# A change to a kernel

A Trainium2 kernel in raw Bass. Each change is traced through the code before it is run; then its result is given, and at the end why.

## The inputs

From the reference program:

~~~python
kernel_name = 'mk_decoder_preln_d2_seqx_r8_0beab3'
~~~

The reference program's inputs, by name, type and shape:

~~~text
x: float32 [4, 256, 256]
ctx_2048: float32 [4, 256, 256]
L0_attn_weight_qkv: float32 [384, 256]
L0_attn_weight_proj: float32 [256, 256]
L0_ffn_w1: float32 [1024, 256]
L0_ffn_w2: float32 [256, 1024]
L1_attn_W_dq: float32 [256, 64]
L1_attn_W_uq: float32 [64, 256]
L1_attn_q_ln_g: float32 [64]
L1_attn_q_ln_b: float32 [64]
L1_attn_W_dkv: float32 [256, 64]
L1_attn_W_ukv: float32 [64, 512]
L1_attn_kv_ln_g: float32 [64]
L1_attn_kv_ln_b: float32 [64]
L1_attn_W_o: float32 [256, 256]
L1_xattn_Wq: float32 [256, 256]
L1_xattn_bq: float32 [256]
L1_xattn_Wkv: float32 [256, 512]
L1_xattn_bkv: float32 [512]
L1_xattn_Wp: float32 [256, 256]
L1_xattn_bp: float32 [256]
L1_ffn_w_cls: float32 [64, 256]
L1_ffn_bias: float32 [64]
L1_ffn_w_gate_up: float32 [32, 256, 256]
L1_ffn_w_down: float32 [32, 128, 256]
~~~

## The kernel

This version passes the check below. Parts that the changes do not touch are left out, as marked.

~~~python
import concourse.bass as bass
from concourse import mybir
from contextlib import ExitStack
F32 = mybir.dt.float32
BF16 = mybir.dt.bfloat16
I16 = mybir.dt.int16
U32 = mybir.dt.uint32
ALU = mybir.AluOpType
ACT = mybir.ActivationFunctionType
AX = mybir.AxisListType
P = 128
NB, SEQ, D = 4, 256, 256
NT = NB * SEQ // P
KD = D // P
H, HD = 16, 16
FF = 1024
KF = FF // P
LOW = 64
NE, NROUTE, TOPK, CAP = 32, 64, 8, 128
SLOTS = NE * CAP
ROUND = 12582912.0
NEG = -1.0e30
YGN = 8
LN255 = 5.541263545158426
EPS = 1e-5
PARITY_ORDER = [0, 2, 4, 6, 1, 3, 5, 7]
IN_ORDER = list(range(NT))
def decoder_kernel(nc, x_in, ctx_in, ctxT_in, wqkvT_in, wprojT_in, w1T_in, w2T_in, wdq_in, wuq_in, qg_in, qb_in,
# ... lines 29 to 31 left out
    with es:
        def sb(name, shape, dt=F32):
            return es.enter_context(nc.sbuf_tensor(name, shape, dt))
        def sem(name):
            return es.enter_context(nc.semaphore(name))
        slot_rows = nc.dram_tensor("slot_rows", [SLOTS, D], F32, kind="Internal").ap()
        y_rows = nc.dram_tensor("y_rows", [SLOTS + P, D], F32, kind="Internal").ap()
        ps = es.enter_context(nc.psum_tensor("ps", [P, 8, 512], F32))
        X = sb("X", [P, NT, D])
        XN = sb("XN", [P, NT, D])
        XT = sb("XT", [P, KD, NT * P])
        AT = sb("AT", [P, NT, D])
# ... lines 44 to 53 left out
        zeros = sb("zeros", [P, 4 * D])
# ... lines 55 to 73 left out
        A = sb("A", [P, 16384])
# ... lines 75 to 83 left out
        CN = A[:, 14464:15488].rearrange("p (t c) -> p t c", t=NT)
        CNT = XN[:, 0:4, :].rearrange("p t c -> p (t c)")
        QT5 = A[:, 0:8192].bitcast(BF16).rearrange("p (h c) -> p h c", h=H)
        KT5 = A[:, 8192:16384].bitcast(BF16).rearrange("p (h c) -> p h c", h=H)
        WG = A[:, 0:4096].rearrange("p (s k c) -> p s k c", s=8, k=KD)
        WD = A[:, 4096:6144].rearrange("p (s c) -> p s c", s=8)
        XE = A[:, 6144:7168].rearrange("p (s c) -> p s c", s=4)
        XET = A[:, 7168:7680].rearrange("p (s k c) -> p s k c", s=2, k=KD)
        SG = A[:, 7680:7936].rearrange("p (s c) -> p s c", s=2)
        HE = A[:, 7936:8192].rearrange("p (s c) -> p s c", s=2)
        YE = A[:, 8192:9216].rearrange("p (s c) -> p s c", s=4)
        YG = A[:, 9216:9216 + YGN * D].rearrange("p (s c) -> p s c", s=YGN)
        w1t = sb("w1t", [P, KD, FF], BF16)
        w2t = sb("w2t", [P, KF, D], BF16)
        SC = sb("SC", [P, 8, 4, H])
# ... lines 99 to 112 left out
        QX = sb("QX", [P, NT, D], BF16)
        QXT = A[:, 4096:4352].bitcast(BF16).rearrange("p (s k c) -> p s k c", s=2, k=KD)
# ... lines 115 to 118 left out
        QH = A[:, 2048:3072].bitcast(BF16).rearrange("p (s c) -> p s c", s=2)
        QHT = A[:, 3072:4096].bitcast(BF16).rearrange("p (s k c) -> p s k c", s=2, k=KF)
# ... lines 121 to 126 left out
        KV = sb("KV", [P, NT, 2 * D])
# ... lines 128 to 137 left out
        VI = sb("VI", [P, NT, D], BF16)
        sq5 = sb("sq5", [P, NT, H])
        rq5 = sb("rq5", [P, NT, H])
        QI = QX
        QI3 = kpart
        kv_flat = KV[:, :, :].rearrange("p t c -> p (t c)")
# ... lines 144 to 150 left out
        L6, BI6, RP6, MK6 = (ctx_sb[:, 2 * i:2 * i + 2, :].rearrange("p a (t e) -> p (a t) e", e=NROUTE) for i in range(4))
        s6 = sb("s6", [P, 6, NT])
        top6 = sb("top6", [P, NT, 8])
        mr6 = sb("mr6", [P, NT, NE], BF16)
        cum6 = sb("cum6", [P, NT, NE], BF16)
        lower = sb("lower", [P, P], BF16)
        onesb = sb("onesb", [P, P], BF16)
        base6 = sb("base6", [P, NE])
        va6 = sb("va6", [P, NT, NE])
        key6 = sb("key6", [P, NT, NE])
        keys6 = sb("keys6", [P, NT, 8])
        idxf = sb("idxf", [P, NT, 8])
        idx_put = sb("idx_put", [P, NT * 8], U32)
        idx_get = sb("idx_get", [P, NT * 8], U32)
        eq6 = AT[:, :, :].rearrange("p t (k e) -> p t k e", e=NE)
        wk6 = sb("wk6", [P, NT, 8])
        names = """x_loaded w0_loaded ctx_loaded w_loaded w1_loaded w2_loaded low_loaded zero_rows
            const_ready zeros_ready pads_ready rstd_e rstd_ready stats_ready aggr_ready xn_ready x_ready tp_psum tp_ready
            qkv_psum qkv_ready prod0_ready prod1_ready step1 exp1_ready at_ready proj_psum
            kv_psum kv_copied kv_ready kscale_ready kq_step vmax_ready vmaxT_psum vscale_ready vrow_psum vrow_ready vint_ready
# ... lines 171 to 174 left out
            s4_psum max4_ready sub4_ready exp4_ready p4T_psum p4T_ready o4_psum r4_ready o4_ready
            q5_psum uq5_ready q5_step q5i_ready q5T_psum q5T_ready k5T_psum k5T_ready pad5_ready xbias_ready
            s5_psum max5_ready bias5_ready exp5_ready pi5_ready p5T_psum p5Te_ready p5To_ready p5V_done o5_psum r5_ready o5_ready out5_ready
            lg_psum step6 exp6_ready cnt6_ready pos6_psum idx_ready rows_put
            xeT_psum xeT_ready gu_psum silu_ready he_ready ye_psum ye_ready out_stored""".split()
        S = {n: sem(n) for n in names}
        xe_loaded = [sem(f"xe_loaded{i}") for i in range(4)]
        wg_loaded = [sem(f"wg_loaded{i}") for i in range(8)]
        ye_stored = [sem(f"ye_stored{i}") for i in range(4)]
        yg_loaded = [sem(f"yg_loaded{i}") for i in range(YGN)]
        block = es.enter_context(nc.Block())
        def row(ap):
            return ap.partition_broadcast(P)
        U4 = NB * H // 2
        SUB_READY, P_READY = 10, 13
        STEPS, LAG5 = 2 * NT, 5
        def wait_pos(eng, semaphore, count):
            if not isinstance(count, int) or count > 0:
                eng.wait_ge(semaphore, count)
        def qkv_heads(t, lo, n):
            return qkv[:, t, :].rearrange("p (g c) -> p g c", g=4)[:, :, lo:lo + n]
# ... lines 196 to 210 left out
        def _(sp):
            sp.dma_start(X[:, :, :], x_in.rearrange("b (j p) d -> p (b j) d", p=P)).then_inc(S["x_loaded"], 16)
            sp.dma_start(wqkvT[:, :, :], wqkvT_in.rearrange("(k p) c -> p k c", p=P)).then_inc(S["w0_loaded"], 16)
            sp.dma_start(wprojT[:, :, :], wprojT_in.rearrange("(k p) c -> p k c", p=P)).then_inc(S["w0_loaded"], 16)
            sp.dma_start(ctxT[:, :, :], ctxT_in.rearrange("(k p) c -> p k c", p=P)).then_inc(S["ctx_loaded"], 16)
            sp.dma_start(wkv5[:, :, :], wkv_in.rearrange("(k p) c -> p k c", p=P)).then_inc(S["ctx_loaded"], 16)
            sp.dma_start(bkvr[:, :], row(bkv_in)).then_inc(S["ctx_loaded"], 16)
            sp.dma_start(ctx_sb[:, :, :], ctx_in.rearrange("b (j p) d -> p (b j) d", p=P)).then_inc(S["ctx_loaded"], 16)
            sp.dma_start(w1stage, w1T_in.rearrange("(k p) c -> p k c", p=P)).then_inc(S["w1_loaded"], 16)
            sp.dma_start(w2stage, w2T_in.rearrange("(k p) c -> p k c", p=P)).then_inc(S["w2_loaded"], 16)
            sp.dma_start(wdown2[:, :, 0:LOW], wdq_in.rearrange("(k p) c -> p k c", p=P)).then_inc(S["low_loaded"], 16)
            sp.dma_start(wdown2[:, :, LOW:2 * LOW], wdkv_in.rearrange("(k p) c -> p k c", p=P)).then_inc(S["low_loaded"], 16)
            sp.wait_ge(S["pads_ready"], 3)
            sp.dma_start(wupq[0:LOW, :, :, 0:HD].rearrange("p g r c -> p (g r) c"), wuq_in.rearrange("l (h c) -> l h c", c=HD)).then_inc(S["low_loaded"], 16)
            sp.dma_start(wupk[LOW:P, :, :, 0:HD].rearrange("p g r c -> p (g r) c"), wukv_in[:, 0:D].rearrange("l (h c) -> l h c", c=HD)).then_inc(S["low_loaded"], 16)
            sp.dma_start(wuv[LOW:P, :], wukv_in[:, D:2 * D]).then_inc(S["low_loaded"], 16)
            for dst, src in ((lng[0:LOW, :], qg_in), (lng[LOW:P, :], kvg_in), (lnb[0:LOW, :], qb_in), (lnb[LOW:P, :], kvb_in)):
                sp.dma_start(dst, src.rearrange("(p a) -> p a", a=1)).then_inc(S["low_loaded"], 16)
            for dst, src in ((woT, woT_in), (wq5, wq_in), (wp5, wp_in), (wclsT, wclsT_in)):
                sp.dma_start(dst[:, :, :], src.rearrange("(k p) c -> p k c", p=P)).then_inc(S["w_loaded"], 16)
            for dst, src in ((bqr, bq_in), (bpr, bp_in), (rbias, rbias_in)):
                sp.dma_start(dst[:, :], row(src)).then_inc(S["w_loaded"], 16)
            sp.wait_ge(S["zeros_ready"], 1)
            if stages >= 6:
                for c in range(SLOTS // (4 * P)):
                    sp.dma_start(slot_rows[c * 4 * P:(c + 1) * 4 * P, :].rearrange("(p a) d -> p (a d)", a=4), zeros[:, :]).then_inc(S["zero_rows"], 16)
                sp.dma_start(y_rows[SLOTS:SLOTS + P, :], zeros[:, 0:D]).then_inc(S["zero_rows"], 16)
                def load_weights(e):
                    sp.dma_start(WG[:, e % 8, :, :], wgu_in[e, :, :].rearrange("(k p) c -> p k c", p=P)).then_inc(wg_loaded[e % 8], 16)
                    sp.dma_start(WD[:, e % 8, :], wdown_in[e, :, :]).then_inc(wg_loaded[e % 8], 16)
                def load_rows(e):
                    sp.dma_start(XE[:, e % 4, :], slot_rows[e * CAP:(e + 1) * CAP, :]).then_inc(xe_loaded[e % 4], 16)
                sp.wait_ge(S["o5_psum"], H)
                for e in range(8):
                    load_weights(e)
                sp.wait_ge(S["rows_put"], 16 * NT * TOPK)
                for e in range(4):
                    load_rows(e)
                for e in range(NE):
                    if e + 4 < NE:
                        sp.wait_ge(S["xeT_psum"], e + 1)
                        load_rows(e + 4)
                    sp.wait_ge(S["ye_ready"], e + 1)
                    sp.dma_start(y_rows[e * CAP:(e + 1) * CAP, :], YE[:, e % 4, :]).then_inc(ye_stored[e % 4], 16)
                    if e + 8 < NE:
                        load_weights(e + 8)
            out_v = out.rearrange("b (j p) d -> p (b j) d", p=P)
            if stages < 6:
                sp.wait_ge(S["x_ready"], 8 * stages)
                sp.dma_start(out_v, X[:, :, :]).then_inc(S["out_stored"], 16)
                sp.wait_ge(S["out_stored"], 16)
            else:
                for t in range(NT):
                    sp.wait_ge(S["x_ready"], 8 * 5 + TOPK * (t + 1))
                    sp.dma_start(out_v[:, t, :], X[:, t, :]).then_inc(S["out_stored"], 16)
                sp.wait_ge(S["out_stored"], 16 * NT)
        @block.gpsimd
        def _(pool):
            g = nc.gpsimd
            g.memset(identf[:, :], 0.0).then_inc(S["const_ready"], 1)
            g.memset(identb[:, :], 0.0).then_inc(S["const_ready"], 1)
            g.memset(neghalf[:, :], -0.5).then_inc(S["const_ready"], 1)
            g.memset(onesf[:, :], 1.0).then_inc(S["const_ready"], 1)
            g.memset(causal[:, :], 0.0).then_inc(S["const_ready"], 1)
            g.memset(lower[:, :], 1.0).then_inc(S["const_ready"], 1)
            g.memset(onesb[:, :], 1.0).then_inc(S["const_ready"], 1)
            pool.wait_ge(S["const_ready"], 7)
            for m in (identf, identb):
                g.affine_select(out=m[:, :], in_=m[:, :], compare_op=ALU.not_equal, fill=1.0, base=0,
                                pattern=[[-1, P]], channel_multiplier=1).then_inc(S["const_ready"], 1)
            g.affine_select(out=causal[:, :], in_=causal[:, :], compare_op=ALU.is_ge, fill=NEG, base=0,
                            pattern=[[-1, P]], channel_multiplier=1).then_inc(S["const_ready"], 1)
            g.affine_select(out=lower[:, :], in_=lower[:, :], compare_op=ALU.is_gt, fill=0.0, base=0,
                            pattern=[[1, P]], channel_multiplier=-1).then_inc(S["const_ready"], 1)
            g.iota(base6[:, :], pattern=[[-CAP, NE]], base=2 * SLOTS, channel_multiplier=0,
                   allow_small_or_imprecise_dtypes=True).then_inc(S["const_ready"], 1)
            g.memset(roundc[:, 0:1], ROUND).then_inc(S["const_ready"], 1)
            g.memset(roundc[:, 1:2], -ROUND).then_inc(S["const_ready"], 1)
            g.memset(SC[:, :, :, :], NEG).then_inc(S["const_ready"], 1)
            for pad in (wupq[:, :, :, :], wupk[:, :, :, :], wuv[:, :]):
                g.memset(pad, 0.0).then_inc(S["pads_ready"], 1)
            g.memset(zeros[:, :], 0.0).then_inc(S["zeros_ready"], 1)
            def norm_rstd(n):
                for s in range(2):
                    tiles = slice(s, NT, 2) if n == 1 else slice(4 * s, 4 * s + 4)
                    pool.wait_ge(S["aggr_ready"], n * NT + 4 * (s + 1))
                    g.tensor_scalar(veps[:, tiles], mv[:, tiles, 1], EPS, None, ALU.add).then_inc(S["rstd_e"], 1)
                    pool.wait_ge(S["rstd_e"], 2 * n + s + 1)
                    g.tensor_tensor(rstd[:, tiles], veps[:, tiles], neghalf[:, 0:4], ALU.pow).then_inc(S["rstd_ready"], 1)
# ... lines 300 to 356 left out
            for t in range(NT if stages >= 5 else 0):
                pool.wait_ge(S["xn_ready"], 4 * NT + t + 1)
                g.tensor_tensor(X[:, t, :], X[:, t, :], bpr[:, :], ALU.add).then_inc(S["xbias_ready"], 1)
            if stages >= 5:
                pool.wait_ge(S["proj_psum"], 2 * NT)
                g.memset(A[:, 0:8192], 0.0).then_inc(S["pad5_ready"], 2)
                g.memset(A[:, 8192:16384], 0.0).then_inc(S["pad5_ready"], 2)
            if stages >= 6:
                norm_rstd(5)
                pool.wait_ge(S["idx_ready"], 1)
                pool.wait_ge(S["zero_rows"], 16 * (SLOTS // (4 * P) + 1))
                for j in range(NT * TOPK):
                    g.indirect_dma_start(out=slot_rows, out_offset=bass.IndirectOffsetOnAxis(ap=idx_put[:, j:j + 1], axis=0),
                                         in_=XN[:, j // TOPK, :], in_offset=None, bounds_check=SLOTS - 1,
                                         oob_is_err=False).then_inc(S["rows_put"], 16)
                for i in range(4):
                    pool.wait_ge(ye_stored[i], 16 * (NE // 4))
                for j in range(NT * TOPK):
                    if j >= YGN:
                        pool.wait_ge(S["x_ready"], 8 * 5 + j - YGN + 1)
                    g.indirect_dma_start(out=YG[:, j % YGN, :], out_offset=None, in_=y_rows[:, :],
                                         in_offset=bass.IndirectOffsetOnAxis(ap=idx_get[:, j:j + 1], axis=0),
                                         bounds_check=SLOTS + P - 1, oob_is_err=False).then_inc(yg_loaded[j % YGN], 16)
        @block.scalar
        def _(act):
            a = nc.scalar
            def copy_T(m, s, t):
                act.wait_ge(S["tp_psum"], m * NT + s + 1)
                a.activation(XT[:, :, t * P:(t + 1) * P], ps[:, s % 2, 0:D].rearrange("p (k c) -> p k c", k=KD), ACT.Copy).then_inc(S["tp_ready"], 1)
# ... lines 386 to 496 left out
            if stages >= 6:
# ... lines 498 to 501 left out
                for s in range(NE + 1):
# ... lines 503 to 507 left out
                    if s >= 1:
                        e = s - 1
                        act.wait_ge(S["gu_psum"], e + 1)
                        if e >= 2:
                            act.wait_ge(S["he_ready"], e - 1)
                        a.activation(SG[:, e % 2, :], ps[:, 2 + e % 2, 0:CAP], ACT.Silu).then_inc(S["silu_ready"], 1)
        @block.tensor
        def _(pe):
            T = nc.tensor
            pe.wait_ge(S["const_ready"], 15)
            def to_T(m, s, src, ready, count):
                c = m * NT + s + 1
                pe.wait_ge(ready, count)
                if c > 2:
                    pe.wait_ge(S["tp_ready"], c - 2)
                for k in range(KD):
                    last = T.transpose(ps[:, s % 2, k * P:(k + 1) * P], src[:, k * P:(k + 1) * P], identf[:, :])
                last.then_inc(S["tp_psum"], 1)
# ... lines 526 to 748 left out
                def transposes(n, b, buf, ready, count):
                    pe.wait_ge(S["pi5_ready"], n + 1)
                    wait_pos(pe, S[ready], count)
                    for k in range(8):
                        done = T.transpose(ps[:, 4 + b, k * 64:(k + 1) * 64].bitcast(BF16), PI5[:, buf, k * P:(k + 1) * P], identb[:, :])
                    done.then_inc(S["p5T_psum"], 1)
# ... lines 755 to 766 left out
                pe.sem_inc(S["o5_psum"], H)
# ... lines 768 to 772 left out
            if stages >= 6:
                for s in range(NT + 1):
                    if s < NT:
                        to_T(6, s, XN[:, s, :], S["xn_ready"], 5 * NT + s + 1)
                    if s >= 1:
# ... lines 778 to 781 left out
                        for k in range(KD):
                            last = T.matmul(ps[:, 2, t * NROUTE:(t + 1) * NROUTE], XT[:, k, t * P:(t + 1) * P], wclsT[:, k, :], start=(k == 0), stop=(k == KD - 1))
                last.then_inc(S["lg_psum"], 1)
                pe.wait_ge(S["cnt6_ready"], 1)
                T.matmul(ps[:, 3, 0:NT * NE], lower[:, :], mr6[:, :, :].rearrange("p t e -> p (t e)"), start=True, stop=False)
                T.matmul(ps[:, 3, 0:NT * NE], onesb[:, :], cum6[:, :, :].rearrange("p t e -> p (t e)"), start=False, stop=True).then_inc(S["pos6_psum"], 1)
                pe.wait_ge(S["idx_ready"], 1)
                for s in range(NE + 2):
                    if s < NE:
                        pe.wait_ge(xe_loaded[s % 4], 16 * (s // 4 + 1))
                        if s >= 2:
                            pe.wait_ge(S["xeT_ready"], s - 1)
                        for k in range(KD):
                            last = T.transpose(ps[:, s % 2, k * P:(k + 1) * P], XE[:, s % 4, k * P:(k + 1) * P], identf[:, :])
                        last.then_inc(S["xeT_psum"], 1)
                    if 1 <= s <= NE:
                        e = s - 1
                        pe.wait_ge(wg_loaded[e % 8], 32 * (e // 8 + 1))
                        pe.wait_ge(S["xeT_ready"], e + 1)
                        if e >= 2:
                            pe.wait_ge(S["he_ready"], e - 1)
                        for f in range(2):
                            for k in range(KD):
                                last = T.matmul(ps[:, 2 + e % 2, f * P:(f + 1) * P], WG[:, e % 8, k, f * P:(f + 1) * P], XET[:, e % 2, k, :], start=(k == 0), stop=(k == KD - 1))
                        last.then_inc(S["gu_psum"], 1)
                    if s >= 2:
                        e = s - 2
                        pe.wait_ge(S["he_ready"], e + 1)
                        if e >= 2:
                            pe.wait_ge(S["ye_ready"], e - 1)
                        T.matmul(ps[:, 4 + e % 2, 0:D], HE[:, e % 2, :], WD[:, e % 8, :], start=True, stop=True).then_inc(S["ye_psum"], 1)
        @block.vector
        def _(dve):
            v = nc.vector
            dve.wait_ge(S["const_ready"], 15)
            def norm(n, count0):
                order = PARITY_ORDER if n == 1 else IN_ORDER
                for s in range(NT):
                    if n == 0:
                        dve.wait_ge(S["x_loaded"], 16)
                    else:
                        dve.wait_ge(S["x_ready"], count0 + s + 1)
                    v.bn_stats(stats[:, order[s], :], X[:, order[s], :]).then_inc(S["stats_ready"], 1)
                for s in range(NT):
                    dve.wait_ge(S["stats_ready"], n * NT + s + 1)
                    v.bn_aggr(mv[:, order[s], :], stats[:, order[s], :]).then_inc(S["aggr_ready"], 1)
                for s in range(NT):
                    t = order[s]
                    dve.wait_ge(S["rstd_ready"], 2 * n + s // 4 + 1)
                    v.tensor_scalar(XN[:, t, :], X[:, t, :], mv[:, t, 0:1], rstd[:, t:t + 1], ALU.subtract, ALU.mult).then_inc(S["xn_ready"], 1)
            def residual(s, t, bank, done, count):
                dve.wait_ge(done, count)
                v.tensor_tensor(X[:, t, :], X[:, t, :], ps[:, bank, 0:D], ALU.add).then_inc(S["x_ready"], 1)
# ... lines 835 to 889 left out
                            v.tensor_tensor(X[:, 2 * i + j, :], X[:, 2 * i + j, :], ps[:, 4 + i % 2, j * D:(j + 1) * D], ALU.add).then_inc(S["x_ready"], 1)
# ... lines 891 to 948 left out
                        v.scalar_tensor_tensor(X[:, u, :], ps[:, 7, 0:D], dq3b[:, u:u + 1], X[:, u, :], ALU.mult, ALU.add).then_inc(S["x_ready"], 1)
# ... lines 950 to 967 left out
                def keys_d(n):
                    dve.wait_ge(S["kup_psum"], n + 1)
                    b, half = n // 2, n % 2
                    for r in range(2, 4):
                        v.tensor_copy(KB4[32 * r:32 * r + 32, b % 2, 2 * half:2 * half + 2, r, :],
                                      ps[32 * r:32 * r + 32, 7, :].rearrange("p (g c) -> p g c", g=2)).then_inc(S["kupd_ready"], 1)
# ... lines 974 to 1048 left out
                def outputs(h, bank):
                    dve.wait_ge(S["p5V_done"], (h + 1) * NT)
                    v.reciprocal(r5[:, :], sum5[:, bass.ds(h * NT, NT)]).then_inc(S["r5_ready"], 1)
                    dve.wait_ge(S["r5_ready"], h + 1)
                    v.tensor_tensor(AT[:, :, bass.ds(h * HD, HD)], ps[:, 6 + bank, 0:P].rearrange("p (t c) -> p t c", t=NT),
                                    r5[:, :].unsqueeze(2).to_broadcast([P, NT, HD]), ALU.mult).then_inc(S["o5_ready"], 1)
# ... lines 1055 to 1065 left out
            if stages >= 6:
                norm(5, 4 * NT)
                c6 = [0]
                def step(inst):
                    inst.then_inc(S["step6"], 1)
                    c6[0] += 1
                    dve.wait_ge(S["step6"], c6[0])
                dve.wait_ge(S["lg_psum"], 1)
                lg = ps[:, 2, :].rearrange("p (t e) -> p t e", t=NT)
                per_tile = lambda a, n: a.unsqueeze(2).to_broadcast([P, NT, n])
                step(v.tensor_reduce(s6[:, 0, :], lg, AX.X, ALU.max))
                step(v.tensor_tensor(L6[:, :, :], lg, per_tile(s6[:, 0, :], NROUTE), ALU.subtract))
                dve.wait_ge(S["exp6_ready"], 1)
                step(v.tensor_reduce(s6[:, 1, :], L6[:, :, :], AX.X, ALU.add))
                step(v.reciprocal(s6[:, 1, :], s6[:, 1, :]))
                step(v.tensor_tensor(L6[:, :, :], L6[:, :, :], per_tile(s6[:, 1, :], NROUTE), ALU.mult))
                step(v.tensor_tensor(BI6[:, :, :], L6[:, :, :], rbias[:, :].unsqueeze(1).to_broadcast([P, NT, NROUTE]), ALU.add))
                for t in range(NT):
                    step(v.max(top6[:, t, :], BI6[:, t, :]))
                for t in range(NT):
                    step(v.match_replace(RP6[:, t, :], top6[:, t, :], BI6[:, t, :], NEG))
                step(v.tensor_tensor(MK6[:, :, :], BI6[:, :, :], RP6[:, :, :], ALU.not_equal))
                step(v.tensor_copy(mr6[:, :, :], MK6[:, :, 0:NE]))
                step(v.memset(cum6[:, 0, :], 0.0))
                for t in range(1, NT):
                    step(v.tensor_tensor(cum6[:, t, :], cum6[:, t - 1, :], mr6[:, t - 1, :], ALU.add))
                dve.sem_inc(S["cnt6_ready"], 1)
                step(v.tensor_tensor(L6[:, :, :], L6[:, :, :], MK6[:, :, :], ALU.mult))
                step(v.tensor_reduce(s6[:, 2, :], L6[:, :, :], AX.X, ALU.add))
                step(v.tensor_scalar(s6[:, 2, :], s6[:, 2, :], 1e-20, None, ALU.add))
                step(v.reciprocal(s6[:, 2, :], s6[:, 2, :]))
                step(v.tensor_scalar(s6[:, 2, :], s6[:, 2, :], 1.5, None, ALU.mult))
                step(v.tensor_tensor(L6[:, :, :], L6[:, :, :], per_tile(s6[:, 2, :], NROUTE), ALU.mult))
                step(v.tensor_reduce(s6[:, 3, :], L6[:, :, NE:NROUTE], AX.X, ALU.add))
                step(v.tensor_scalar(s6[:, 3, :], s6[:, 3, :], 1.0, None, ALU.add))
                step(v.tensor_tensor(L6[:, :, 0:NE], L6[:, :, 0:NE], per_tile(s6[:, 3, :], NE), ALU.mult))
                dve.wait_ge(S["pos6_psum"], 1)
                pos = ps[:, 3, 0:NT * NE].rearrange("p (t e) -> p t e", t=NT)
                step(v.scalar_tensor_tensor(va6[:, :, :], pos, float(CAP), mr6[:, :, :], ALU.is_lt, ALU.mult))
                step(v.tensor_tensor(key6[:, :, :], base6[:, :].unsqueeze(1).to_broadcast([P, NT, NE]), pos, ALU.subtract))
                step(v.tensor_tensor(key6[:, :, :], key6[:, :, :], va6[:, :, :], ALU.mult))
                for t in range(NT):
                    step(v.max(keys6[:, t, :], key6[:, t, :]))
                step(v.tensor_scalar(idxf[:, :, :], keys6[:, :, :], -1.0, 2.0 * SLOTS, ALU.mult, ALU.add))
                flat = idxf[:, :, :].rearrange("p t k -> p (t k)")
                step(v.tensor_copy(idx_put[:, :], flat))
                step(v.tensor_scalar(idx_get[:, :], flat, float(SLOTS), None, ALU.min))
                dve.sem_inc(S["idx_ready"], 1)
                for t in range(NT):
                    step(v.tensor_tensor(eq6[:, t, :, :], key6[:, t, :].unsqueeze(1).to_broadcast([P, 8, NE]), keys6[:, t, :].unsqueeze(2).to_broadcast([P, 8, NE]), ALU.is_equal))
                    step(v.tensor_tensor(eq6[:, t, :, :], eq6[:, t, :, :], L6[:, t, 0:NE].unsqueeze(1).to_broadcast([P, 8, NE]), ALU.mult))
                step(v.tensor_reduce(wk6[:, :, :], eq6, AX.X, ALU.add))
                for s in range(NE + 1):
                    if s < NE:
                        dve.wait_ge(S["silu_ready"], s + 1)
                        if s >= 2:
                            dve.wait_ge(S["ye_psum"], s - 1)
                        v.tensor_tensor(HE[:, s % 2, :], SG[:, s % 2, :], ps[:, 2 + s % 2, CAP:2 * CAP], ALU.mult).then_inc(S["he_ready"], 1)
                    if s >= 1:
                        e = s - 1
                        dve.wait_ge(S["ye_psum"], e + 1)
                        if e >= 4:
                            dve.wait_ge(ye_stored[e % 4], 16 * (e // 4))
                        v.tensor_copy(YE[:, e % 4, :], ps[:, 4 + e % 2, 0:D]).then_inc(S["ye_ready"], 1)
                for j in range(NT * TOPK):
                    t = j // TOPK
                    dve.wait_ge(yg_loaded[j % YGN], 16 * (j // YGN + 1))
                    dve.wait_ge(S["x_ready"], 8 * 5 + j)
                    v.scalar_tensor_tensor(X[:, t, :], YG[:, j % YGN, :], wk6[:, t, j % TOPK:j % TOPK + 1], X[:, t, :], ALU.mult, ALU.add).then_inc(S["x_ready"], 1)
_ARGS = [("x", None), ("ctx_2048", None), ("ctx_2048", (2, 0, 1)), ("L0_attn_weight_qkv", (1, 0)), ("L0_attn_weight_proj", (1, 0)),
         ("L0_ffn_w1", (1, 0)), ("L0_ffn_w2", (1, 0)), ("L1_attn_W_dq", None), ("L1_attn_W_uq", None), ("L1_attn_q_ln_g", None),
         ("L1_attn_q_ln_b", None), ("L1_attn_W_dkv", None), ("L1_attn_W_ukv", None), ("L1_attn_kv_ln_g", None), ("L1_attn_kv_ln_b", None),
# ... lines 1138 to 1140 left out
STAGES = 6
def kernel(**inputs):
# ... lines 1143 to 1147 left out
    for i, (name, order) in enumerate(_ARGS):
# ... lines 1149 to 1155 left out
        args.append(nc.dram_tensor(f"in_{i}", a.shape, mybir.dt.from_np(a.dtype), kind="ExternalInput").ap())
    out = nc.dram_tensor("out_0", (NB, SEQ, D), F32, kind="ExternalOutput").ap()
# ... lines 1158 to 1161 left out
~~~

## The check

Each version is built for the chip and then run in the instruction-level simulator with its race detector on. The run must end, and the outputs must be finite and agree with the reference within bounds. A version can fail by a data race, a semaphore race, a deadlock, NaN or inf, wrong values, a read of memory that it has not written, or a refusal by the build. The simulator fills memory that was never written with NaN and refuses most reads of bytes that still belong to an earlier tile.

## Change 1, to the kernel above

~~~diff
--- before.py
+++ after.py
@@ -17,10 +17,12 @@
 KF = FF // P
 LOW = 64
 NE, NROUTE, TOPK, CAP = 32, 64, 8, 128
-SLOTS = NE * CAP
+DUMP = NB * SEQ
+ROWS = DUMP + CAP
+WS, EG = 16, 4
+LEAD = 2 * EG
 ROUND = 12582912.0
 NEG = -1.0e30
-YGN = 8
 LN255 = 5.541263545158426
 EPS = 1e-5
 PARITY_ORDER = [0, 2, 4, 6, 1, 3, 5, 7]
@@ -34,8 +36,8 @@
             return es.enter_context(nc.sbuf_tensor(name, shape, dt))
         def sem(name):
             return es.enter_context(nc.semaphore(name))
-        slot_rows = nc.dram_tensor("slot_rows", [SLOTS, D], F32, kind="Internal").ap()
-        y_rows = nc.dram_tensor("y_rows", [SLOTS + P, D], F32, kind="Internal").ap()
+        x_rows = nc.dram_tensor("x_rows", [ROWS, D], F32, kind="Internal").ap()
+        sums = [nc.dram_tensor(f"sums{i}", [ROWS, D], F32, kind="Internal").ap() for i in range(2)]
         ps = es.enter_context(nc.psum_tensor("ps", [P, 8, 512], F32))
         X = sb("X", [P, NT, D])
         XN = sb("XN", [P, NT, D])
@@ -85,14 +87,14 @@
         CNT = XN[:, 0:4, :].rearrange("p t c -> p (t c)")
         QT5 = A[:, 0:8192].bitcast(BF16).rearrange("p (h c) -> p h c", h=H)
         KT5 = A[:, 8192:16384].bitcast(BF16).rearrange("p (h c) -> p h c", h=H)
-        WG = A[:, 0:4096].rearrange("p (s k c) -> p s k c", s=8, k=KD)
-        WD = A[:, 4096:6144].rearrange("p (s c) -> p s c", s=8)
-        XE = A[:, 6144:7168].rearrange("p (s c) -> p s c", s=4)
-        XET = A[:, 7168:7680].rearrange("p (s k c) -> p s k c", s=2, k=KD)
-        SG = A[:, 7680:7936].rearrange("p (s c) -> p s c", s=2)
-        HE = A[:, 7936:8192].rearrange("p (s c) -> p s c", s=2)
-        YE = A[:, 8192:9216].rearrange("p (s c) -> p s c", s=4)
-        YG = A[:, 9216:9216 + YGN * D].rearrange("p (s c) -> p s c", s=YGN)
+        WG = A[:, 0:512 * WS].rearrange("p (s k c) -> p s k c", s=WS, k=KD)
+        WD = A[:, 8192:8192 + 256 * WS].rearrange("p (s c) -> p s c", s=WS)
+        XE = A[:, 12288:13312].rearrange("p (s c) -> p s c", s=4)
+        XET = A[:, 13312:13824].rearrange("p (s k c) -> p s k c", s=2, k=KD)
+        SG = A[:, 13824:14080].rearrange("p (s c) -> p s c", s=2)
+        HE = A[:, 14080:14336].rearrange("p (s c) -> p s c", s=2)
+        YE = A[:, 14336:15360].rearrange("p (s c) -> p s c", s=4)
+        SUM = A[:, 0:2 * NT * D].rearrange("p (a t c) -> p a t c", a=2, t=NT)
         w1t = sb("w1t", [P, KD, FF], BF16)
         w2t = sb("w2t", [P, KF, D], BF16)
         SC = sb("SC", [P, 8, 4, H])
@@ -155,16 +157,17 @@
         cum6 = sb("cum6", [P, NT, NE], BF16)
         lower = sb("lower", [P, P], BF16)
         onesb = sb("onesb", [P, P], BF16)
-        base6 = sb("base6", [P, NE])
-        va6 = sb("va6", [P, NT, NE])
-        key6 = sb("key6", [P, NT, NE])
-        keys6 = sb("keys6", [P, NT, 8])
-        idxf = sb("idxf", [P, NT, 8])
-        idx_put = sb("idx_put", [P, NT * 8], U32)
-        idx_get = sb("idx_get", [P, NT * 8], U32)
-        eq6 = AT[:, :, :].rearrange("p t (k e) -> p t k e", e=NE)
-        wk6 = sb("wk6", [P, NT, 8])
-        names = """x_loaded w0_loaded ctx_loaded w_loaded w1_loaded w2_loaded low_loaded zero_rows
+        iota6 = sb("iota6", [P, CAP], BF16)
+        SEL = kv_flat[:, 0:2048].bitcast(BF16).rearrange("p (s t c) -> p s t c", s=4, t=NT)
+        LR = kv_flat[:, 2048:2048 + NT * NE * 4].bitcast(BF16).rearrange("p (t e c) -> p t e c", t=NT, e=NE)
+        pos6 = sb("pos6", [P, NT, NE])
+        wr6 = sb("wr6", [P, NT, NE])
+        dump6 = sb("dump6", [P, 2])
+        empty6 = sb("empty6", [P, 2, EG])
+        list6 = sb("list6", [P, 2, EG, 2])
+        slot_token = sb("slot_token", [P, NE], U32)
+        slot_weight = sb("slot_weight", [P, NE])
+        names = """x_loaded w0_loaded ctx_loaded w_loaded w1_loaded w2_loaded low_loaded rows_zero
             const_ready zeros_ready pads_ready rstd_e rstd_ready stats_ready aggr_ready xn_ready x_ready tp_psum tp_ready
             qkv_psum qkv_ready prod0_ready prod1_ready step1 exp1_ready at_ready proj_psum
             kv_psum kv_copied kv_ready kscale_ready kq_step vmax_ready vmaxT_psum vscale_ready vrow_psum vrow_ready vint_ready
@@ -175,13 +178,13 @@
             s4_psum max4_ready sub4_ready exp4_ready p4T_psum p4T_ready o4_psum r4_ready o4_ready
             q5_psum uq5_ready q5_step q5i_ready q5T_psum q5T_ready k5T_psum k5T_ready pad5_ready xbias_ready
             s5_psum max5_ready bias5_ready exp5_ready pi5_ready p5T_psum p5Te_ready p5To_ready p5V_done o5_psum r5_ready o5_ready out5_ready
-            lg_psum step6 exp6_ready cnt6_ready pos6_psum idx_ready rows_put
-            xeT_psum xeT_ready gu_psum silu_ready he_ready ye_psum ye_ready out_stored""".split()
+            lg_psum step6 exp6_ready cnt6_ready pos6_psum lr_const x_stored sel_ready list_psum list_step list_ready
+            xeT_psum xeT_ready gu_psum silu_ready he_ready ye_psum ye_ready sums_added out_stored""".split()
         S = {n: sem(n) for n in names}
         xe_loaded = [sem(f"xe_loaded{i}") for i in range(4)]
         wg_loaded = [sem(f"wg_loaded{i}") for i in range(8)]
-        ye_stored = [sem(f"ye_stored{i}") for i in range(4)]
-        yg_loaded = [sem(f"yg_loaded{i}") for i in range(YGN)]
+        sums_loaded = [sem(f"sums_loaded{i}") for i in range(NT // 2)]
+        ye_added = [sem(f"ye_added{i}") for i in range(2)]
         block = es.enter_context(nc.Block())
         def row(ap):
             return ap.partition_broadcast(P)
@@ -232,38 +235,40 @@
                 sp.dma_start(dst[:, :], row(src)).then_inc(S["w_loaded"], 16)
             sp.wait_ge(S["zeros_ready"], 1)
             if stages >= 6:
-                for c in range(SLOTS // (4 * P)):
-                    sp.dma_start(slot_rows[c * 4 * P:(c + 1) * 4 * P, :].rearrange("(p a) d -> p (a d)", a=4), zeros[:, :]).then_inc(S["zero_rows"], 16)
-                sp.dma_start(y_rows[SLOTS:SLOTS + P, :], zeros[:, 0:D]).then_inc(S["zero_rows"], 16)
+                for acc in sums:
+                    for c in range(DUMP // (4 * P)):
+                        sp.dma_start(acc[c * 4 * P:(c + 1) * 4 * P, :].rearrange("(p a) d -> p (a d)", a=4), zeros[:, :]).then_inc(S["rows_zero"], 16)
+                    sp.dma_start(acc[DUMP:ROWS, :], zeros[:, 0:D]).then_inc(S["rows_zero"], 16)
+                sp.dma_start(x_rows[DUMP:ROWS, :], zeros[:, 0:D]).then_inc(S["rows_zero"], 16)
                 def load_weights(e):
-                    sp.dma_start(WG[:, e % 8, :, :], wgu_in[e, :, :].rearrange("(k p) c -> p k c", p=P)).then_inc(wg_loaded[e % 8], 16)
-                    sp.dma_start(WD[:, e % 8, :], wdown_in[e, :, :]).then_inc(wg_loaded[e % 8], 16)
-                def load_rows(e):
-                    sp.dma_start(XE[:, e % 4, :], slot_rows[e * CAP:(e + 1) * CAP, :]).then_inc(xe_loaded[e % 4], 16)
+                    sp.dma_start(WG[:, e % WS, :, :], wgu_in[e, :, :].rearrange("(k p) c -> p k c", p=P)).then_inc(wg_loaded[e % 8], 16)
+                    sp.dma_start(WD[:, e % WS, :], wdown_in[e, :, :]).then_inc(wg_loaded[e % 8], 16)
                 sp.wait_ge(S["o5_psum"], H)
                 for e in range(8):
                     load_weights(e)
-                sp.wait_ge(S["rows_put"], 16 * NT * TOPK)
-                for e in range(4):
-                    load_rows(e)
-                for e in range(NE):
-                    if e + 4 < NE:
-                        sp.wait_ge(S["xeT_psum"], e + 1)
-                        load_rows(e + 4)
-                    sp.wait_ge(S["ye_ready"], e + 1)
-                    sp.dma_start(y_rows[e * CAP:(e + 1) * CAP, :], YE[:, e % 4, :]).then_inc(ye_stored[e % 4], 16)
-                    if e + 8 < NE:
-                        load_weights(e + 8)
+                for c in range(2):
+                    sp.wait_ge(S["xn_ready"], 5 * NT + 4 * (c + 1))
+                    sp.dma_start(x_rows[c * 4 * P:(c + 1) * 4 * P, :].rearrange("(t p) d -> p t d", p=P), XN[:, 4 * c:4 * c + 4, :]).then_inc(S["x_stored"], 16)
+                for e in range(8, NE):
+                    sp.wait_ge(wg_loaded[e % 8], 32 * (e // 8))
+                    if e >= WS:
+                        sp.wait_ge(S["ye_psum"], e - WS + 1)
+                    load_weights(e)
             out_v = out.rearrange("b (j p) d -> p (b j) d", p=P)
             if stages < 6:
                 sp.wait_ge(S["x_ready"], 8 * stages)
                 sp.dma_start(out_v, X[:, :, :]).then_inc(S["out_stored"], 16)
                 sp.wait_ge(S["out_stored"], 16)
             else:
-                for t in range(NT):
-                    sp.wait_ge(S["x_ready"], 8 * 5 + TOPK * (t + 1))
-                    sp.dma_start(out_v[:, t, :], X[:, t, :]).then_inc(S["out_stored"], 16)
-                sp.wait_ge(S["out_stored"], 16 * NT)
+                for i in range(2):
+                    sp.wait_ge(ye_added[i], 16 * (NE // 2))
+                for c in range(NT // 2):
+                    for i in range(2):
+                        sp.dma_start(SUM[:, i, 2 * c:2 * c + 2, :], sums[i][c * 2 * P:(c + 1) * 2 * P, :].rearrange("(t p) d -> p t d", p=P)).then_inc(sums_loaded[c], 16)
+                for c in range(NT // 2):
+                    sp.wait_ge(S["x_ready"], 8 * 5 + 2 * (c + 1))
+                    sp.dma_start(out_v[:, 2 * c:2 * c + 2, :], X[:, 2 * c:2 * c + 2, :]).then_inc(S["out_stored"], 16)
+                sp.wait_ge(S["out_stored"], 16 * (NT // 2))
         @block.gpsimd
         def _(pool):
             g = nc.gpsimd
@@ -282,7 +287,11 @@
                             pattern=[[-1, P]], channel_multiplier=1).then_inc(S["const_ready"], 1)
             g.affine_select(out=lower[:, :], in_=lower[:, :], compare_op=ALU.is_gt, fill=0.0, base=0,
                             pattern=[[1, P]], channel_multiplier=-1).then_inc(S["const_ready"], 1)
-            g.iota(base6[:, :], pattern=[[-CAP, NE]], base=2 * SLOTS, channel_multiplier=0,
+            g.iota(iota6[:, :], pattern=[[1, CAP]], base=-256, channel_multiplier=0,
+                   allow_small_or_imprecise_dtypes=True).then_inc(S["const_ready"], 1)
+            g.iota(dump6[:, 0:1], pattern=[[0, 1]], base=DUMP, channel_multiplier=1,
+                   allow_small_or_imprecise_dtypes=True).then_inc(S["const_ready"], 1)
+            g.iota(dump6[:, 1:2], pattern=[[0, 1]], base=-DUMP, channel_multiplier=-1,
                    allow_small_or_imprecise_dtypes=True).then_inc(S["const_ready"], 1)
             g.memset(roundc[:, 0:1], ROUND).then_inc(S["const_ready"], 1)
             g.memset(roundc[:, 1:2], -ROUND).then_inc(S["const_ready"], 1)
@@ -363,20 +372,33 @@
                 g.memset(A[:, 8192:16384], 0.0).then_inc(S["pad5_ready"], 2)
             if stages >= 6:
                 norm_rstd(5)
-                pool.wait_ge(S["idx_ready"], 1)
-                pool.wait_ge(S["zero_rows"], 16 * (SLOTS // (4 * P) + 1))
-                for j in range(NT * TOPK):
-                    g.indirect_dma_start(out=slot_rows, out_offset=bass.IndirectOffsetOnAxis(ap=idx_put[:, j:j + 1], axis=0),
-                                         in_=XN[:, j // TOPK, :], in_offset=None, bounds_check=SLOTS - 1,
-                                         oob_is_err=False).then_inc(S["rows_put"], 16)
-                for i in range(4):
-                    pool.wait_ge(ye_stored[i], 16 * (NE // 4))
-                for j in range(NT * TOPK):
-                    if j >= YGN:
-                        pool.wait_ge(S["x_ready"], 8 * 5 + j - YGN + 1)
-                    g.indirect_dma_start(out=YG[:, j % YGN, :], out_offset=None, in_=y_rows[:, :],
-                                         in_offset=bass.IndirectOffsetOnAxis(ap=idx_get[:, j:j + 1], axis=0),
-                                         bounds_check=SLOTS + P - 1, oob_is_err=False).then_inc(yg_loaded[j % YGN], 16)
+                pool.wait_ge(S["o5_psum"], H)
+                g.iota(LR[:, :, :, 0], pattern=[[0, NT], [0, NE]], base=0, channel_multiplier=1,
+                       allow_small_or_imprecise_dtypes=True).then_inc(S["lr_const"], 1)
+                g.iota(LR[:, :, :, 1], pattern=[[P, NT], [0, NE]], base=0, channel_multiplier=0,
+                       allow_small_or_imprecise_dtypes=True).then_inc(S["lr_const"], 1)
+                g.memset(LR[:, :, :, 2], 0.0).then_inc(S["lr_const"], 1)
+                g.memset(LR[:, :, :, 6:8], 1.0).then_inc(S["lr_const"], 1)
+                def gather(e):
+                    pool.wait_ge(S["list_ready"], e // EG + 1)
+                    if e >= 4:
+                        pool.wait_ge(S["xeT_psum"], e - 3)
+                    g.indirect_dma_start(out=XE[:, e % 4, :], out_offset=None, in_=x_rows,
+                                         in_offset=bass.IndirectOffsetOnAxis(ap=slot_token[:, e:e + 1], axis=0),
+                                         bounds_check=ROWS - 1, oob_is_err=True).then_inc(xe_loaded[e % 4], 16)
+                pool.wait_ge(S["x_stored"], 32)
+                pool.wait_ge(S["rows_zero"], 16 * 7)
+                for e in range(3):
+                    gather(e)
+                for s in range(NE):
+                    if s + 3 < NE:
+                        gather(s + 3)
+                    pool.wait_ge(S["ye_ready"], s + 1)
+                    if s >= 2:
+                        pool.wait_ge(ye_added[s % 2], 16 * (s // 2))
+                    g.indirect_dma_start(out=sums[s % 2], out_offset=bass.IndirectOffsetOnAxis(ap=slot_token[:, s:s + 1], axis=0),
+                                         in_=YE[:, s % 4, :], in_offset=None, bounds_check=ROWS - 1,
+                                         oob_is_err=True, compute_op=ALU.add).then_inc(ye_added[s % 2], 16)
         @block.scalar
         def _(act):
             a = nc.scalar
@@ -514,7 +536,7 @@
         @block.tensor
         def _(pe):
             T = nc.tensor
-            pe.wait_ge(S["const_ready"], 15)
+            pe.wait_ge(S["const_ready"], 17)
             def to_T(m, s, src, ready, count):
                 c = m * NT + s + 1
                 pe.wait_ge(ready, count)
@@ -785,7 +807,16 @@
                 pe.wait_ge(S["cnt6_ready"], 1)
                 T.matmul(ps[:, 3, 0:NT * NE], lower[:, :], mr6[:, :, :].rearrange("p t e -> p (t e)"), start=True, stop=False)
                 T.matmul(ps[:, 3, 0:NT * NE], onesb[:, :], cum6[:, :, :].rearrange("p t e -> p (t e)"), start=False, stop=True).then_inc(S["pos6_psum"], 1)
-                pe.wait_ge(S["idx_ready"], 1)
+                def slot_list(e):
+                    pe.wait_ge(S["sel_ready"], e + 1)
+                    if e % EG == 0 and e >= 2 * EG:
+                        pe.wait_ge(S["list_ready"], e // EG - 1)
+                    for t in range(NT):
+                        last = T.matmul(ps[:, 6 + (e // EG) % 2, (e % EG) * 8:(e % EG) * 8 + 8], SEL[:, e % 4, t, :], LR[:, t, e, :], start=(t == 0), stop=(t == NT - 1))
+                    last.then_inc(S["list_psum"], 1)
+                pe.wait_ge(S["lr_const"], 4)
+                for e in range(LEAD):
+                    slot_list(e)
                 for s in range(NE + 2):
                     if s < NE:
                         pe.wait_ge(xe_loaded[s % 4], 16 * (s // 4 + 1))
@@ -802,18 +833,20 @@
                             pe.wait_ge(S["he_ready"], e - 1)
                         for f in range(2):
                             for k in range(KD):
-                                last = T.matmul(ps[:, 2 + e % 2, f * P:(f + 1) * P], WG[:, e % 8, k, f * P:(f + 1) * P], XET[:, e % 2, k, :], start=(k == 0), stop=(k == KD - 1))
+                                last = T.matmul(ps[:, 2 + e % 2, f * P:(f + 1) * P], WG[:, e % WS, k, f * P:(f + 1) * P], XET[:, e % 2, k, :], start=(k == 0), stop=(k == KD - 1))
                         last.then_inc(S["gu_psum"], 1)
+                    if s + LEAD < NE:
+                        slot_list(s + LEAD)
                     if s >= 2:
                         e = s - 2
                         pe.wait_ge(S["he_ready"], e + 1)
                         if e >= 2:
                             pe.wait_ge(S["ye_ready"], e - 1)
-                        T.matmul(ps[:, 4 + e % 2, 0:D], HE[:, e % 2, :], WD[:, e % 8, :], start=True, stop=True).then_inc(S["ye_psum"], 1)
+                        T.matmul(ps[:, 4 + e % 2, 0:D], HE[:, e % 2, :], WD[:, e % WS, :], start=True, stop=True).then_inc(S["ye_psum"], 1)
         @block.vector
         def _(dve):
             v = nc.vector
-            dve.wait_ge(S["const_ready"], 15)
+            dve.wait_ge(S["const_ready"], 17)
             def norm(n, count0):
                 order = PARITY_ORDER if n == 1 else IN_ORDER
                 for s in range(NT):
@@ -1066,10 +1099,11 @@
             if stages >= 6:
                 norm(5, 4 * NT)
                 c6 = [0]
-                def step(inst):
+                def step(inst, last=True):
                     inst.then_inc(S["step6"], 1)
                     c6[0] += 1
-                    dve.wait_ge(S["step6"], c6[0])
+                    if last:
+                        dve.wait_ge(S["step6"], c6[0])
                 dve.wait_ge(S["lg_psum"], 1)
                 lg = ps[:, 2, :].rearrange("p (t e) -> p t e", t=NT)
                 per_tile = lambda a, n: a.unsqueeze(2).to_broadcast([P, NT, n])
@@ -1081,15 +1115,15 @@
                 step(v.tensor_tensor(L6[:, :, :], L6[:, :, :], per_tile(s6[:, 1, :], NROUTE), ALU.mult))
                 step(v.tensor_tensor(BI6[:, :, :], L6[:, :, :], rbias[:, :].unsqueeze(1).to_broadcast([P, NT, NROUTE]), ALU.add))
                 for t in range(NT):
-                    step(v.max(top6[:, t, :], BI6[:, t, :]))
+                    step(v.max(top6[:, t, :], BI6[:, t, :]), t == NT - 1)
                 for t in range(NT):
-                    step(v.match_replace(RP6[:, t, :], top6[:, t, :], BI6[:, t, :], NEG))
-                step(v.tensor_tensor(MK6[:, :, :], BI6[:, :, :], RP6[:, :, :], ALU.not_equal))
-                step(v.tensor_copy(mr6[:, :, :], MK6[:, :, 0:NE]))
+                    step(v.match_replace(RP6[:, t, :], top6[:, t, :], BI6[:, t, :], NEG), t == NT - 1)
+                step(v.tensor_tensor(mr6[:, :, :], BI6[:, :, 0:NE], RP6[:, :, 0:NE], ALU.not_equal), False)
                 step(v.memset(cum6[:, 0, :], 0.0))
                 for t in range(1, NT):
                     step(v.tensor_tensor(cum6[:, t, :], cum6[:, t - 1, :], mr6[:, t - 1, :], ALU.add))
                 dve.sem_inc(S["cnt6_ready"], 1)
+                step(v.tensor_tensor(MK6[:, :, :], BI6[:, :, :], RP6[:, :, :], ALU.not_equal))
                 step(v.tensor_tensor(L6[:, :, :], L6[:, :, :], MK6[:, :, :], ALU.mult))
                 step(v.tensor_reduce(s6[:, 2, :], L6[:, :, :], AX.X, ALU.add))
                 step(v.tensor_scalar(s6[:, 2, :], s6[:, 2, :], 1e-20, None, ALU.add))
@@ -1099,39 +1133,56 @@
                 step(v.tensor_reduce(s6[:, 3, :], L6[:, :, NE:NROUTE], AX.X, ALU.add))
                 step(v.tensor_scalar(s6[:, 3, :], s6[:, 3, :], 1.0, None, ALU.add))
                 step(v.tensor_tensor(L6[:, :, 0:NE], L6[:, :, 0:NE], per_tile(s6[:, 3, :], NE), ALU.mult))
+                w = L6[:, :, 0:NE]
+                step(v.tensor_copy(LR[:, :, :, 3], w))
+                step(v.tensor_tensor(wr6[:, :, :], w, LR[:, :, :, 3], ALU.subtract))
+                step(v.tensor_copy(LR[:, :, :, 4], wr6[:, :, :]))
+                step(v.tensor_tensor(LR[:, :, :, 5], wr6[:, :, :], LR[:, :, :, 4], ALU.subtract))
                 dve.wait_ge(S["pos6_psum"], 1)
                 pos = ps[:, 3, 0:NT * NE].rearrange("p (t e) -> p t e", t=NT)
-                step(v.scalar_tensor_tensor(va6[:, :, :], pos, float(CAP), mr6[:, :, :], ALU.is_lt, ALU.mult))
-                step(v.tensor_tensor(key6[:, :, :], base6[:, :].unsqueeze(1).to_broadcast([P, NT, NE]), pos, ALU.subtract))
-                step(v.tensor_tensor(key6[:, :, :], key6[:, :, :], va6[:, :, :], ALU.mult))
-                for t in range(NT):
-                    step(v.max(keys6[:, t, :], key6[:, t, :]))
-                step(v.tensor_scalar(idxf[:, :, :], keys6[:, :, :], -1.0, 2.0 * SLOTS, ALU.mult, ALU.add))
-                flat = idxf[:, :, :].rearrange("p t k -> p (t k)")
-                step(v.tensor_copy(idx_put[:, :], flat))
-                step(v.tensor_scalar(idx_get[:, :], flat, float(SLOTS), None, ALU.min))
-                dve.sem_inc(S["idx_ready"], 1)
-                for t in range(NT):
-                    step(v.tensor_tensor(eq6[:, t, :, :], key6[:, t, :].unsqueeze(1).to_broadcast([P, 8, NE]), keys6[:, t, :].unsqueeze(2).to_broadcast([P, 8, NE]), ALU.is_equal))
-                    step(v.tensor_tensor(eq6[:, t, :, :], eq6[:, t, :, :], L6[:, t, 0:NE].unsqueeze(1).to_broadcast([P, 8, NE]), ALU.mult))
-                step(v.tensor_reduce(wk6[:, :, :], eq6, AX.X, ALU.add))
+                step(v.scalar_tensor_tensor(pos6[:, :, :], mr6[:, :, :], -256.0, pos, ALU.mult, ALU.add))
+                def select(e):
+                    if e >= 4:
+                        dve.wait_ge(S["list_psum"], e - 3)
+                    for t in range(NT):
+                        last = v.tensor_scalar(SEL[:, e % 4, t, :], iota6[:, :], pos6[:, t, e:e + 1], None, ALU.is_equal)
+                    last.then_inc(S["sel_ready"], 1)
+                def lists(n):
+                    dve.wait_ge(S["list_psum"], EG * (n + 1))
+                    pl = ps[:, 6 + n % 2, 0:EG * 8].rearrange("p (e c) -> p e c", e=EG)
+                    v.tensor_scalar(empty6[:, n % 2, :], pl[:, :, 6], dump6[:, 1:2], dump6[:, 0:1], ALU.mult, ALU.add).then_inc(S["list_step"], 1)
+                    v.tensor_reduce(list6[:, n % 2, :, :], pl[:, :, 0:6].rearrange("p e (a c) -> p e a c", a=2), AX.X, ALU.add).then_inc(S["list_step"], 1)
+                    dve.wait_ge(S["list_step"], 3 * n + 2)
+                    v.tensor_copy(slot_weight[:, EG * n:EG * n + EG], list6[:, n % 2, :, 1]).then_inc(S["list_step"], 1)
+                    v.tensor_tensor(slot_token[:, EG * n:EG * n + EG], list6[:, n % 2, :, 0], empty6[:, n % 2, :], ALU.add).then_inc(S["list_ready"], 1)
+                for e in range(EG):
+                    select(e)
+                lists(0)
+                for e in range(EG, LEAD):
+                    select(e)
+                lists(1)
                 for s in range(NE + 1):
                     if s < NE:
                         dve.wait_ge(S["silu_ready"], s + 1)
                         if s >= 2:
                             dve.wait_ge(S["ye_psum"], s - 1)
                         v.tensor_tensor(HE[:, s % 2, :], SG[:, s % 2, :], ps[:, 2 + s % 2, CAP:2 * CAP], ALU.mult).then_inc(S["he_ready"], 1)
+                    if s + LEAD < NE:
+                        select(s + LEAD)
                     if s >= 1:
                         e = s - 1
                         dve.wait_ge(S["ye_psum"], e + 1)
+                        dve.wait_ge(S["list_step"], 3 * (e // EG) + 3)
                         if e >= 4:
-                            dve.wait_ge(ye_stored[e % 4], 16 * (e // 4))
-                        v.tensor_copy(YE[:, e % 4, :], ps[:, 4 + e % 2, 0:D]).then_inc(S["ye_ready"], 1)
-                for j in range(NT * TOPK):
-                    t = j // TOPK
-                    dve.wait_ge(yg_loaded[j % YGN], 16 * (j // YGN + 1))
-                    dve.wait_ge(S["x_ready"], 8 * 5 + j)
-                    v.scalar_tensor_tensor(X[:, t, :], YG[:, j % YGN, :], wk6[:, t, j % TOPK:j % TOPK + 1], X[:, t, :], ALU.mult, ALU.add).then_inc(S["x_ready"], 1)
+                            dve.wait_ge(ye_added[e % 2], 16 * (e // 2 - 1))
+                        v.tensor_scalar(YE[:, e % 4, :], ps[:, 4 + e % 2, 0:D], slot_weight[:, e:e + 1], None, ALU.mult).then_inc(S["ye_ready"], 1)
+                    if s % EG == EG - 1 and s + LEAD < NE:
+                        lists((s + LEAD) // EG)
+                for t in range(NT):
+                    dve.wait_ge(sums_loaded[t // 2], 32)
+                    v.tensor_tensor(SUM[:, 0, t, :], SUM[:, 0, t, :], SUM[:, 1, t, :], ALU.add).then_inc(S["sums_added"], 1)
+                    dve.wait_ge(S["sums_added"], t + 1)
+                    v.tensor_tensor(X[:, t, :], X[:, t, :], SUM[:, 0, t, :], ALU.add).then_inc(S["x_ready"], 1)
 _ARGS = [("x", None), ("ctx_2048", None), ("ctx_2048", (2, 0, 1)), ("L0_attn_weight_qkv", (1, 0)), ("L0_attn_weight_proj", (1, 0)),
          ("L0_ffn_w1", (1, 0)), ("L0_ffn_w2", (1, 0)), ("L1_attn_W_dq", None), ("L1_attn_W_uq", None), ("L1_attn_q_ln_g", None),
          ("L1_attn_q_ln_b", None), ("L1_attn_W_dkv", None), ("L1_attn_W_ukv", None), ("L1_attn_kv_ln_g", None), ("L1_attn_kv_ln_b", None),
~~~

### Trace

1. The diff, in order.
 - Constants: `SLOTS`, `YGN` go; `DUMP`=1024, `ROWS`=1152, `WS`=16, `EG`=4, `LEAD`=8 come.
 - DRAM: `x_rows` and two `sums` of [1152, 256].
 - Views on `A`: `WG` 0:8192, `WD` 8192:12288, `XE`, `XET`, `SG`, `HE`, `YE` up to 15360, `SUM` 0:4096.
 - SBUF: `SEL`, `LR` on `kv_flat`; small tiles `iota6`, `pos6`, `wr6`, `dump6`, `empty6`, `list6`, `slot_token`, `slot_weight`.
 - Semaphores: `rows_zero`, `lr_const`, `x_stored`, `sel_ready`, `list_psum`, `list_step`, `list_ready`, `sums_added`, `sums_loaded`, `ye_added`.
 - SP: zero fills, `x_rows` store, weight ring, final sums.
 - Pool: two more constant iotas, `LR` columns, gathers, accumulating scatters.
 - PE: `slot_list` into banks 6 and 7, indices `% WS`.
 - DVE: `step(..., last)`, `LR` split of weights, `pos6`, `select`, `lists`, weighted `YE`, final add.

2. Constants. The old sum was 7+2+1+1+1+2+1 = 15 increments of `const_ready`. One iota becomes three, so 17, and the PE and DVE waits say 17. Any ACT wait on it is in lines left out. `iota6` holds -256..-129, exact in bf16.

3. DRAM fills. Each `sums` gets 1024/512 = 2 fills plus one for 128 dump rows, so 6 for both, plus one for `x_rows`: 7. The pool waits `16 * 7`, and `x_stored` 32 for two stores. Every row that a gather can name is then written.

4. Weight ring. For e=8 SP waits `wg_loaded[0]` >= 32, so the two loads of expert 0 have landed before the same semaphore is reused. For e=16 it waits `ye_psum` >= 1, after which expert 0's `WG` and `WD` reads are over. For e=31 it waits `wg_loaded[7]` >= 96 and `ye_psum` >= 16. PE's `32 * (e // 8 + 1)` matches. `A` is taken over after `o5_psum` reaches H, as the first weights were; the lines before that `sem_inc` are partly left out.

5. `LR` and `SEL`. `LR` needs 8*32*8 bf16 = 1024 fp32 words at 2048, and `SEL` 4*8*128 bf16 = 2048 words at 0; `KV` has 4096. Could the pool overwrite stage 5 data in `kv_flat`? `norm_rstd(5)` makes it wait for the statistics of the completed stage 5 `X`, which closes that for the printed dependencies. Pool writes columns 0, 1, 2, 6, 7 and DVE 3, 4, 5, which are disjoint. PE waits `lr_const` >= 4 and `sel_ready`, the latter behind DVE's waited steps.

6. DVE steps without a wait. The eight `max` calls write separate tiles and the last waits for the whole count; `match_replace` likewise. `mr6` is unwaited, but the following `memset` step waits for a count that includes it. `pos6` is pos-256 for a selected expert, matching slot `pos` only below 128; unselected entries are at least 0 and match nothing. The selection arithmetic holds.

7. List banks. Four experts use columns 0:32 of bank 6 or 7 with groups run one after another. The Trainium skill's PSUM page says `first_mm` clears bits and not data over the bank, so finished columns keep their sums. Before reusing bank 6 at e=8, PE waits `list_ready` >= 1, and DVE's two PSUM reads of `lists(0)` finish before that through `list_step` >= 2. No bank conflict is found.

8. Prologue by hand. DVE runs `select(0..3)`, giving `sel_ready` 4. PE runs `slot_list(0..3)`, giving `list_psum` 4. `lists(0)` sets `list_ready` 1. `select(4)` waits `list_psum` >= 1, `select(7)` waits >= 4; `sel_ready` becomes 8. PE completes `slot_list(7)`, `list_psum` is 8, and `lists(1)` sets `list_ready` 2. The pool can gather experts 0 to 2. All engines reach the main loop.

9. Main loop, first trip. Does PE ask for a selection that DVE has not yet reached? At s=0 PE transposes `XE[:, 0]` and increments `xeT_psum`. The block `if 1 <= s <= NE` is skipped, so no `gu_psum` is issued. Then `if s + LEAD < NE:` is true (8 < 32), and `slot_list(8)` begins with `pe.wait_ge(S["sel_ready"], e + 1)`, that is 9. The value is 8.

10. The ninth increment comes only from `select(8)`, in DVE's trip s=0. Before it, DVE executes `dve.wait_ge(S["silu_ready"], s + 1)`, that is 1, then `HE`. `silu_ready` is incremented by ACT in its trip s=1, e=0, after `act.wait_ge(S["gu_psum"], e + 1)`, that is 1. `gu_psum` reaches 1 only at PE's trip s=1, behind PE's blocked wait at s=0.

11. Can another line supply any edge? `sel_ready` is a new name and its only increment is `last.then_inc(S["sel_ready"], 1)` in `select`, called eight times before the loop. `gu_psum` has its only printed increment in the PE loop, under `s >= 1`. PE's wait precedes that matmul in its own instruction stream; the PSUM page says matmuls keep program order, and the pulling ahead of weight loads cannot issue a matmul past an earlier blocked one. Thus PE waits for DVE, DVE for ACT, and ACT for PE. Timing does not enter: the cycle exists on every schedule.

12. Remaining places. Accumulating scatters on each `sums[i]` are chained by `ye_added[s % 2]` >= `16 * (s // 2)`, which honours the DMA page's warning that an accumulate must wait for the earlier one. Dump rows are 1024 + partition, so indices are unique. `YE` for e=4 waits `ye_added[0]` >= 16, the scatter of expert 0. `SUM` loads come after both chains reach 256, past all `WG` reads. The final adds wait on `sums_loaded` 32 and `sums_added`. These hold, but the run never gets there.

13. Weighing. Earlier code shows no race, unwritten read or illegal operand; stage 5 is only partly visible. The certain fault is the three-engine cycle at s=0: PE on `sel_ready` 9, DVE on `silu_ready` 1, ACT on `gu_psum` 1. The forecast is that the run stops there with nothing able to advance.

Verdict before the run: it deadlocks (chance of passing: 3 in 100).

### Result

The version deadlocked.

~~~text
DeadlockException: Deadlock detected!
simulate(): machine quiescent with 20 timeline(s) still parked — deadlock:
  core 0 I-133: parked on SemWait { wait: SyncWait { sync_type: semaphore, id: 228, ant_name: Some("ye_psum"), wait_mode: sem_ge_imm, wait_value: Some(1), wait_reg: None }, receive_overhead_ns: 0 }
  core 0 I-1701: parked on SemWait { wait: SyncWait { sync_type: semaphore, id: 223, ant_name: Some("xeT_psum"), wait_mode: sem_ge_imm, wait_value: Some(2), wait_reg: None }, receive_overhead_ns: 8 }
  core 0 I-4936: parked on SemWait { wait: SyncWait { sync_type: semaphore, id: 219, ant_name: Some("sel_ready"), wait_mode: sem_ge_imm, wait_value: Some(9), wait_reg: None }, receive_overhead_ns: 12 }
  core 0 I-563: parked on SemWait { wait: SyncWait { sync_type: semaphore, id: 229, ant_name: Some("ye_ready"), wait_mode: sem_ge_imm, wait_value: Some(1), wait_reg: None }, receive_overhead_ns: 8 }
  core 0 I-7466: parked on SemWait { wait: SyncWait { sync_type: semaphore, id: 226, ant_name: Some("silu_ready"), wait_mode: sem_ge_imm, wait_value: Some(1), wait_reg: None }, receive_overhead_ns: 7 }
[cut]
~~~

## Trying a fix

Steps 9 to 11 found this: `sel_ready` 9 is PE at `slot_list(8)`, `silu_ready` 1 is DVE before `select(8)`. ACT is parked on `xeT_psum` 2, likely before `gu_psum`; PE's trip 1 supplies both. Calling each in-loop `slot_list` one PE trip later, between gate-up and down matmuls, cures every trip.

~~~diff
--- before.py
+++ after.py
@@ -836,6 +836,6 @@
                                 last = T.matmul(ps[:, 2 + e % 2, f * P:(f + 1) * P], WG[:, e % WS, k, f * P:(f + 1) * P], XET[:, e % 2, k, :], start=(k == 0), stop=(k == KD - 1))
                         last.then_inc(S["gu_psum"], 1)
-                    if s + LEAD < NE:
-                        slot_list(s + LEAD)
+                    if s >= 1 and s + LEAD - 1 < NE:
+                        slot_list(s + LEAD - 1)
                     if s >= 2:
                         e = s - 2
~~~

PE trip s now needs `select(s + 7)`, which DVE reaches after `HE` of s-1, fed by the gate-up matmul just issued, and before `YE` of s-2. Calls still cover experts 8 to 31, the last at s=24. `lists(2)` at DVE s=3 needs `list_psum` 12, supplied in PE trip 4 ahead of its down matmul. The ring waits still close. The main risk is a race or value fault that the deadlock hid, in scatters or left-out stage 5 lines. Chance of passing: 83 in 100.

The patched version passed the check.

The run confirms that moving `slot_list` alone lets the expert loop end, with `lists` left where it was, and that the scatters and sums behind it pass the simulator; the patched version was not run on a chip. It cures the fault and gives up one PE trip of the lookahead. That ACT's wait on `xeT_psum` stands before `gu_psum` was a guess at left-out lines. No other printed place needs mending.

## Why change 1 failed

The rule comes from the code: an engine's stream runs in order, so a wait placed ahead of the work that leads to its own increment never ends. Before the change the expert loop held no selection: PE passed one wait, `pe.wait_ge(S["idx_ready"], 1)`, ahead of the loop, after DVE had finished the routing indices without any expert's output. The change put a producer and a consumer of lists inside the loop and gave both the index `s + LEAD`, although PE's gate-up matmul already runs one trip behind DVE's `HE`. A chip would hang too: the cycle lies in the program's waits, not in timing.

The trace in hindsight. The forecast was right, by the true cause, and steps 9 to 11 decided it. Step 13 names the wrong wait for ACT, which had not yet come to `gu_psum` 1; both that wait and the one where it stopped need PE's trip s=1, so the cycle stands. Step 12 checked the later accumulates and sums, which the failing run never reached; the patched version keeps those lines and passes the simulator. Steps 4 and 5 rested partly on left-out stage 5 lines; the failing run parks in the expert loop, past them. The trace did not test `lists` inside the loop; the patched version leaves it in place and passes.

To carry over. When a lookahead is added to a software-pipelined loop, run the first trips on every engine, up to the one in which each new wait first needs an increment made inside the loop, and check that the increment it needs does not depend on work that its own engine issues after the wait, in the same trip or a later one.
